# A change to a kernel

A Trainium2 kernel in raw Bass. Each change is traced through the code before it is run; then its result is given, and at the end why.

## The inputs

From the reference program:

~~~python
kernel_name = 'mk_xattn_ffn_d1_seqx_r2_2a6144'
~~~

The reference program's inputs, by name, type and shape:

~~~text
x: float32 [1, 4096, 512]
ctx_1024: float32 [1, 3202, 512]
L0_xattn_Wk: float32 [512, 512]
L0_xattn_Wv: float32 [512, 512]
L0_xattn_bv: float32 [512]
L0_xattn_Wq: float32 [512, 512]
L0_xattn_bq: float32 [512]
L0_xattn_Wo: float32 [512, 512]
L0_xattn_bo: float32 [512]
L0_ffn_w_router: float32 [512, 16]
L0_ffn_w_fc: float32 [16, 512, 256]
L0_ffn_w_gate: float32 [16, 512, 256]
L0_ffn_w_proj: float32 [16, 256, 512]
~~~

## The kernel

This version passes the check below. Parts that the changes do not touch are left out, as marked.

~~~python
from contextlib import ExitStack
import concourse.bass as bass
from concourse import mybir
ALU = mybir.AluOpType
ACT = mybir.ActivationFunctionType
AX_X = mybir.AxisListType.X
F32, F16, BF16, I32 = mybir.dt.float32, mybir.dt.float16, mybir.dt.bfloat16, mybir.dt.int32
P = 128
EPS = 1e-5
XN_S = 2.0 ** 10
W_S = 2.0 ** 10
CTX_S = 2.0 ** 7
# ... lines 13 to 23 left out
def build(nc, x, ctx_in, Wk, Wv, bv, Wq, bq, Wo, bo, w_router, w_fc, w_gate, w_proj, out):
    _, T, D = x.shape
    S = ctx_in.shape[1]
# ... lines 27 to 30 left out
    NK = S // P
    TAIL = S - NK * P
    CAP = 2 * T // E
    SM = float(D) ** -0.5
    assert D == 512 and 0 < TAIL <= 2 and CAP == 512 and NK % G4 == 1 and H == 2 * P
# ... lines 36 to 46 left out
    with ExitStack() as whole:
        def sem(name):
            return whole.enter_context(nc.semaphore(name))
        def sb(name, shape, dt, ctx=whole):
            return ctx.enter_context(nc.sbuf_tensor(name, shape, dt))
# ... lines 52 to 54 left out
        bo_row = sb("bo_row", [P, D], F32)
# ... lines 56 to 67 left out
        with ExitStack() as attn:
# ... lines 69 to 71 left out
            v_tail = sb("v_tail", [P, TAIL, D], F32, attn)
# ... lines 73 to 82 left out
def setup(nc, v):
    sb, sem = v["sb"], v["sem"]
    x_t, ctx2, tbl_dram, TW, y_dram, T = (v[n] for n in ("x_t", "ctx2", "tbl_dram", "TW", "y_dram", "T"))
    Wk, Wv, bv, Wq, bq, Wo, bo = (v[n] for n in ("Wk", "Wv", "bv", "Wq", "bq", "Wo", "bo"))
    D, S, KT, G4, NK, TAIL, E, CAP = (v[n] for n in ("D", "S", "KT", "G4", "NK", "TAIL", "E", "CAP"))
    ident, nhalf, bo_row, s_const = (v[n] for n in ("ident", "nhalf", "bo_row", "s_const"))
    ident16, id_rdy = v["ident16"], v["id_rdy"]
    kT, vv, v_tail = v["kT"], v["vv"], v["v_tail"]
# ... lines 91 to 93 left out
    with ExitStack() as c:
# ... lines 95 to 104 left out
        cT_tail = sb("cT_tail", [P, 2 * KT, TAIL], F16, c)
# ... lines 106 to 122 left out
        tail_f = raw_f[0:TAIL, 2:4, :].rearrange("p k h -> p (k h)")
        cT_wide = vv[:, NK - 2:NK].rearrange("p n h d -> p (n h d)")[:, 0:2 * KT * TAIL * P]\
# ... lines 125 to 162 left out
        with nc.Block() as block:
# ... lines 164 to 186 left out
            def _(pool):
# ... lines 188 to 195 left out
                pool.tensor_copy(cT_wide, cT_tail[:].rearrange("p k t -> p (k t)").unsqueeze(2)
                                 .to_broadcast([P, 2 * KT * TAIL, P])).then_inc(tl_put, 1)
# ... lines 198 to 210 left out
                pool.tensor_copy(cT[:, NC % 2, :, P:P + TAIL], cT_tail[:]).then_inc(tl_put, 1)
            @block.scalar
            def _(act):
# ... lines 214 to 217 left out
                def ctx_high(n):
# ... lines 219 to 221 left out
                    act.activation(c16[:, n % 2, 0:D], c_raw[:, n % G4, :], ACT.Copy, scale=CTX_S).then_inc(c_hi, 1)
                def query_high(t):
# ... lines 224 to 226 left out
                    act.activation(q16[:, 0:D], xqs[:], ACT.Copy, scale=XN_S).then_inc(x_hi, 1)
                def item_high(n, kind, j, cols=512):
# ... lines 229 to 231 left out
                    act.activation(out, item_bank(i)[:, 0:cols], ACT.Copy, scale=1.0 / W_S).then_inc(i_hi, 1)
                def turned(kind, n):
# ... lines 234 to 237 left out
                    act.activation(turned_to(kind, n), turn[0][:].rearrange("p (q c) -> p q c", c=P),
                                   ACT.Copy).then_inc(t_act, 1)
                act.wait_ge(s_const, 5)
                act.activation(ident16[:], ident[:], ACT.Copy).then_inc(id_rdy, 1)
                for u in range(KT):
                    act.wait_ge(wo_pe, u + 1)
                    act.activation(woT[:, u, :], bank[u][:], ACT.Copy).then_inc(wo_sb, 1)
                act.wait_ge(tl_t, 1)
                act.activation(cT_tail[:, 0:KT, :], bank[3][:, 0:KT * TAIL].rearrange("p (t c) -> p t c", c=TAIL),
                               ACT.Copy, scale=CTX_S).then_inc(tl_hi, 1)
                for u in range(KT):
                    act.wait_ge(w_pe, u + 1)
                    act.activation(g_w[:, u, 0, :], g_bank[u][:], ACT.Copy, scale=W_S).then_inc(w_hi, 1)
# ... lines 251 to 256 left out
                for u in range(KT):
                    act.wait_ge(w_pe, KT + u + 1)
                    act.activation(m_w[:, u, 0, :], m_bank[u][:], ACT.Copy, scale=W_S).then_inc(w_hi, 1)
                turned("c", 2)
                act.wait_ge(bo_pe, 1)
                act.activation(bo_row[:], bo_bank[:], ACT.Copy).then_inc(bo_done, 1)
                for i in range(TAIL):
                    act.wait_ge(vt_pe, i + 1)
                    act.activation(v_tail[:, i, :], vt_bank[i][:], ACT.Copy, scale=1.0 / W_S).then_inc(vt_out, 1)
# ... lines 266 to 283 left out
                for k in range(KT):
                    item_high(NC, "k", k, P + TAIL)
# ... lines 286 to 289 left out
            def _(dve):
# ... lines 291 to 319 left out
                dve.tensor_tensor(bo_s[:], bo_s[:], bo_c[:], ALU.add)
# ... lines 321 to 331 left out
                for k in range(KT):
                    dve.tensor_scalar(w_q[:, k, :], w_q[:, k, :], wq_m[:, k:k + 1], None, ALU.add).then_inc(wq_rdy, 1)
                dve.wait_ge(tl_hi, 1)
                dve.scalar_tensor_tensor(out=cT_tail[:, KT:2 * KT, :],
                                         in0=bank[3][:, 0:KT * TAIL].rearrange("p (t c) -> p t c", c=TAIL),
                                         scalar=CTX_S, in1=cT_tail[:, 0:KT, :],
                                         op0=ALU.mult, op1=ALU.subtract).then_inc(tl_lo, 1)
                def query(t, k):
                    if k == 0:
# ... lines 341 to 345 left out
                        dve.tensor_scalar(var_e[:], mv[:, 1:2], EPS, None, ALU.add).then_inc(ve_ready, 1)
# ... lines 347 to 387 left out
                for k in range(KT):
                    item_low(NC, "k", k, P + TAIL)
                item_low(NC, "v", 0)
            @block.tensor
            def _(pe):
                def own_bank(i):
# ... lines 394 to 396 left out
                    elif 4 <= i < 4 + TAIL:
# ... lines 398 to 440 left out
                for u in range(KT):
# ... lines 442 to 447 left out
                    if u == 0:
                        pe.wait_ge(s_small, 48)
                        for t in range(KT):
                            last = pe.transpose(bank[3][:, t * TAIL:(t + 1) * TAIL], tail_f[:, t * P:(t + 1) * P],
                                                ident[0:TAIL, 0:TAIL])
# ... lines 453 to 473 left out
                for i in range(TAIL):
                    if i:
                        pe.wait_ge(w_lo, KT + 1)
                    for t in range(KT):
                        last = three_passes(pe, vt_bank[i][:],
                                            (cT_wide[:, t * TAIL + i, :], cT_wide[:, (KT + t) * TAIL + i, :]),
# ... lines 480 to 492 left out
                pe.wait_ge(tl_put, 2)
                for k in range(KT):
                    keys(NC, k, P + TAIL)
                values(NC, 0)
def wait_for(engine, semaphore, n):
    if not isinstance(n, int) or n > 0:
        engine.wait_ge(semaphore, n)
def attend(nc, v):
    sb, sem = v["sb"], v["sem"]
    x_t, y_dram, rows_dram, w_router = (v[n] for n in ("x_t", "y_dram", "rows_dram", "w_router"))
    blocks_q, blocks_r = v["blocks_q"], v["blocks_r"]
    tbl_dram, TW = v["tbl_dram"], v["TW"]
    D, S, KT, NT, NK, TAIL, E, CAP, SM = (v[n] for n in ("D", "S", "KT", "NT", "NK", "TAIL", "E", "CAP", "SM"))
    ident, nhalf, bo_row = (v[n] for n in ("ident", "nhalf", "bo_row"))
    kT, vv, v_tail = v["kT"], v["vv"], v["v_tail"]
    qt, q_in, xq, xqs, q16, xrT = v["qt"], v["q_in"], v["xq"], v["xqs"], v["q16"], v["xrT"]
    raw_g, raw_f, raw_p, wg_in, wf_in, wp_in = (v[n] for n in ("raw_g", "raw_f", "raw_p", "wg_in", "wf_in", "wp_in"))
    w_gate, w_fc, w_proj, ident16, id_rdy = (v[n] for n in ("w_gate", "w_fc", "w_proj", "ident16", "id_rdy"))
    R12, PP, P12, OH2, tot1 = (v[n] for n in ("R12", "PP", "P12", "OH2", "tot1"))
    CH = 4
    NCH = -(-NK // CH)
    chunk = [(CH * c, min(CH * (c + 1), NK)) for c in range(NCH)]
    groups = ((0, 2 * CH), (2 * CH, 4 * CH), (4 * CH, NK))
    NG = len(groups)
    SKIP = float(1 << 20)
    BL = 32
    NB = P // BL
    assert TAIL == 2
    def group_of(tile):
        return [a <= tile < b for a, b in groups].index(True)
    with ExitStack() as c_:
        def buf(name, shape, dt):
            return sb(name, shape, dt, c_)
        s_T = [buf(f"s_T{b}", [P, NK, P], F32) for b in range(2)]
        pT = [buf(f"pT{b}", [P, 2, NK, P], F16) for b in range(2)]
        rm = buf("rm", [P, CH, P], F32)
        rm1 = buf("rm1", [P, P], F32)
        mx = buf("mx", [P, 1], F32)
        diag = buf("diag", [P, P], F32)
        m_b = buf("m_b", [P, P], F32)
        ones_f = buf("ones_f", [P, P], F32)
        e_bias = buf("e_bias", [P, 1], F32)
# ... lines 535 to 541 stand in the diff
        sum1 = buf("sum1", [P, P], F32)
        rs_v = buf("rs_v", [P, 1], F32)
        rinv = buf("rinv", [P, 1], F32)
        x_in = buf("x_in", [P, D], F32)
        xb = buf("xb", [P, D], F32)
        x1 = buf("x1", [P, D], F32)
        xs2 = buf("xs2", [P, D], F32)
        row16 = buf("row16", [P, 2 * D], F16)
        q_bl = buf("q_bl", [P, 2 * D], F16)
        w_r16 = buf("w_r16", [P, KT, 2, E], F16)
        st6 = buf("st6b", [P, 6], F32)
        mv = buf("mvb", [P, 2], F32)
        var_e = buf("var_eb", [P, 1], F32)
        rstd = buf("rstdb", [P, 1], F32)
        st_q = buf("st_q", [P, 6], F32)
        mv_q = buf("mv_q", [P, 2], F32)
        var_q = buf("var_q", [P, 1], F32)
        rstd_q = buf("rstd_q", [P, 1], F32)
        shift_q = buf("shift_q", [P, 1], F32)
        w_r = buf("w_r", [P, KT, E], F32)
        rev = buf("rev", [P, E], F32)
        lg = buf("lg", [P, E], F32)
        hit = buf("hit", [P, E], F32)
        lg2 = buf("lg2", [P, E], F32)
        m12 = buf("m12", [P, 2], F32)
        r12 = buf("r12", [P, 2], F32)
        negm = buf("negm", [P, 1], F32)
        rex = buf("rex", [P, E], F32)
        oh = buf("oh", [P, 2, E], BF16)
        acc_oh = buf("acc_oh", [P, 2, E], BF16)
        before = buf("before", [P, P], BF16)
        ones_b = buf("ones_b", [P, P], BF16)
        sel = buf("sel", [P, 2, E], F32)
        sg = buf("sg", [P, 2], F32)
        off = buf("off", [P, 2], F32)
        ia = buf("ia", [P, 2], F32)
        ib = buf("ib", [P, 2], F32)
        ic = buf("ic", [P, 2], F32)
        idf = buf("idf", [P, 2], F32)
        idx = buf("idx", [P, 2], I32)
        tok_all = buf("tok_all", [P, NT, 2], F32)
        tok = buf("tok", [P, 2, TW], F32)
        s_exp = buf("s_exp", [P, 1], F32)
        e_two = buf("e_two", [P, 1], F32)
        sc = [c_.enter_context(nc.psum_tensor(f"sc{i}", [P, 512], F32)) for i in range(3)]
        acc = c_.enter_context(nc.psum_tensor("acc", [P, 512], F32))
        ps_m = c_.enter_context(nc.psum_tensor("ps_m", [P, 512], F32))
        ps_x = c_.enter_context(nc.psum_tensor("ps_x", [P, 512], F32))
        ps_y = c_.enter_context(nc.psum_tensor("ps_y", [P, 512], F32))
        turn = c_.enter_context(nc.psum_tensor("turn", [P, 2 * KT, P], F16))
        a_const = sem("a_const")
        a_wr = sem("a_wr")
        sc_pe = sem("sc_pe")
        sc_cp = sem("sc_cp")
        rm_rdy, mx_pe, dg_rdy, mb_pe, mb_rdy = sem("rm_rdy"), sem("mx_pe"), sem("dg_rdy"), sem("mb_pe"), sem("mb_rdy")
        st_rdy, pt_rdy = sem("st_rdy"), sem("pt_rdy")
        sub_rdy, ex_rdy = sem("sub_rdy"), sem("ex_rdy")
        p_hi, p_lo = sem("p_hi"), sem("p_lo")
        pv_part = sem("pv_part")
# ... lines 601 to 607 stand in the diff
        x1_out = sem("x1_out")
        mv_rdy = sem("mv_rdy")
        rs_rdy = sem("rs_rdy")
        xs_rdy = sem("xs_rdy")
        xs_hi = sem("xs_hi")
        xs_lo = sem("xs_lo")
        wr_hi = sem("wr_hi")
        wr_lo = sem("wr_lo")
        lg_pe = sem("lg_pe")
        oh_rdy = sem("oh_rdy")
        rx_done = sem("rx_done")
        pos_pe = sem("pos_pe")
        idx_rdy = sem("idx_rdy")
        scat = sem("scat")
        r_out = sem("r_out")
        tot_pe = sem("tot_pe")
        q_ld = sem("q_ld")
        q_var = sem("q_var")
        q_rstd = sem("q_rstd")
        q_xs = sem("q_xs")
        q_hi = sem("q_hi")
        q_lo = sem("q_lo")
        with nc.Block() as block:
            @block.sync
            def _(sp):
                def load_xq(t):
                    wait_for(sp, q_xs, t - 2)
                    sp.dma_start(xq[:], x_t[bass.ds(t, 1)].rearrange("a p c -> p (a c)")).then_inc(q_ld, 16)
                def load_x(t):
                    sp.dma_start(x_in[:], x_t[bass.ds(t, 1)].rearrange("a p c -> p (a c)")).then_inc(x_ld, 16)
                def store_x1(t):
                    sp.wait_ge(x1_rdy, t + 1)
                    sp.dma_start(y_dram[bass.ds(P * t, P), :], x1[:]).then_inc(x1_out, 16)
                def store_rows(t):
                    sp.wait_ge(xs_lo, t + 1)
                    sp.dma_start(rows_dram[bass.ds(P * t, P), :], row16[:]).then_inc(r_out, 16)
                def blocks_in(dest, blocks, done):
                    for i in range(NB):
                        sp.dma_start(dest[BL * i:BL * (i + 1)].rearrange("d k (g c) -> d k g c", c=BL),
                                     blocks.rearrange("(g d) (k i c) -> i d k g c", d=BL, i=NB, c=BL)[i]).then_inc(done, 16)
                def turn_query(t):
                    sp.wait_ge(qb_rdy, t - 1)
# ... lines 650 to 658 left out
                def step(t, post, more_x, more_q, turn_q):
                    if post:
                        store_x1(t - 1)
                        store_rows(t - 1)
                    if more_q:
                        load_xq(t + 3)
                    if turn_q:
                        turn_query(t + 2)
                    if more_x:
                        sp.wait_ge(xb_rdy, t + 1)
                        load_x(t + 1)
                step(0, False, True, True, True)
                step(1, True, True, True, True)
                with sp.Fori(2, NT - 3) as t:
                    step(t, True, True, True, True)
                step(NT - 3, True, True, False, True)
                step(NT - 2, True, True, False, False)
                step(NT - 1, True, False, False, False)
                store_x1(NT - 1)
                store_rows(NT - 1)
                sp.wait_ge(x1_out, 16 * NT)
                sp.wait_ge(r_out, 16 * NT)
                sp.wait_ge(q_in, 16 * NB * (NT - 2))
            @block.gpsimd
            def _(pool):
                pool.memset(before[:], 1.0).then_inc(a_const, 1)
                pool.memset(ones_b[:], 1.0).then_inc(a_const, 1)
                pool.memset(acc_oh[:], 0.0).then_inc(a_const, 1)
                pool.memset(sg[:, 0:1], 1.0).then_inc(a_const, 1)
                pool.memset(sg[:, 1:2], -1.0).then_inc(a_const, 1)
                pool.memset(off[:, 0:1], float(E * CAP)).then_inc(a_const, 1)
                pool.memset(off[:, 1:2], float(2 * E * CAP + CAP - 1)).then_inc(a_const, 1)
                pool.iota(rev[:], [[-1, E]], base=E, channel_multiplier=0,
                          allow_small_or_imprecise_dtypes=True).then_inc(a_const, 1)
                pool.memset(tok[:], 0.0).then_inc(a_const, 1)
                pool.iota(tok_all[:], [[P, NT], [0, 2]], base=0, channel_multiplier=1,
                          allow_small_or_imprecise_dtypes=True).then_inc(a_const, 1)
                pool.memset(ones_f[:], 1.0).then_inc(a_const, 1)
                pool.memset(e_bias[:], PR_LN * LN2).then_inc(a_const, 1)
                pool.wait_ge(a_const, 12)
                pool.affine_select(out=before[:], in_=before[:], compare_op=ALU.is_gt, fill=0.0, base=0,
                                   pattern=[[1, P]], channel_multiplier=-1).then_inc(a_const, 1)
# ... lines 701 to 712 stand in the diff
                def scatter(t):
                    wait_for(pool, scat, 32 * t)
                    pool.wait_ge(idx_rdy, t + 1)
                    pool.tensor_tensor(idf[:], ia[:], ic[:], ALU.add)
                    pool.tensor_copy(tok[:, :, 0], tok_all[:, bass.ds(t, 1), :].rearrange("p a k -> p (a k)"))
                    pool.tensor_copy(tok[:, :, 1], P12[:, bass.ds(t, 1), :].rearrange("p a k -> p (a k)"))
                    pool.drain()
                    pool.tensor_copy(idx[:], idf[:])
                    pool.drain()
                    for k in range(2):
                        pool.indirect_dma_start(tbl_dram, bass.IndirectOffsetOnAxis(ap=idx[:, k:k + 1], axis=0),
                                                tok[:, k, :], None, bounds_check=2 * E * CAP - 1,
                                                oob_is_err=False).then_inc(scat, 16)
                def deviation_q(t):
                    pool.wait_ge(q_var, t - 1)
                    pool.tensor_tensor(rstd_q[:], var_q[:], nhalf[:], ALU.pow)
                    pool.drain()
                    pool.tensor_tensor(mr_q[:], mv_q[:, 0:1], rstd_q[:], ALU.mult)
                    pool.drain()
                    pool.tensor_tensor(shift_q[:], ones_f[:, 0:1], mr_q[:], ALU.subtract).then_inc(q_rstd, 1)
                def sums(t, h):
                    for c in range(1, NCH):
                        a, b = chunk[c]
                        pool.wait_ge(ex_rdy, NG * t + group_of(a) + 1)
                        before_it = s_T[h][:, 0:CH, :] if c == 1 else sum4[:, 0:b - a, :]
                        pool.tensor_tensor(sum4[:, 0:b - a, :], before_it, s_T[h][:, a:b, :], ALU.add)
                        pool.drain()
                    pool.tensor_tensor(sum4[:, 0:2, :], sum4[:, 0:2, :], sum4[:, 2:4, :], ALU.add)
                    pool.drain()
                    wait_for(pool, rs_pe, t)
                    pool.tensor_tensor(sum1[:], sum4[:, 0, :], sum4[:, 1, :], ALU.add).then_inc(sum_rdy, 1)
                def step(t, h, post, more, more_q, placed=True):
                    if post:
                        deviation(t - 1)
                    if more_q:
# ... lines 748 to 756 stand in the diff
                with pool.Fori(1, NT // 2 - 1) as m:
                    for h in range(2):
                        step(2 * m + h, h, True, True, True)
                step(NT - 2, 0, True, True, False)
                step(NT - 1, 1, True, False, False)
                scatter(NT - 2)
                deviation(NT - 1)
                scatter(NT - 1)
                pool.wait_ge(scat, 32 * NT)
            @block.scalar
            def _(act):
                def copied(t, h, c):
                    a, b = chunk[c]
                    act.wait_ge(sc_pe, NCH * t + c + 1)
                    if not isinstance(t, int) or t > 1:
                        act.wait_ge(p_lo, NG * (t - 2) + group_of(a) + 1)
                        act.wait_ge(sum_rdy, t - 1)
                    act.activation(s_T[h][:, a:b, :].rearrange("p k c -> p (k c)"), sc[c % 3][:, 0:(b - a) * P],
                                   ACT.Copy).then_inc(sc_cp, 1)
                def tail_exp(t):
                    act.wait_ge(st_rdy, t + 1)
                    wait_for(act, rinv_rdy, t)
                    act.activation(p_tail[:], s_tail[:], ACT.Exp, bias=e_bias[:], scale=SM / (XN_S * CTX_S)).then_inc(pt_rdy, 1)
                def exponentials(t, h, g):
                    a, b = groups[g]
                    act.wait_ge(sub_rdy, NG * t + g + 1)
                    act.activation(s_T[h][:, a:b, :], s_T[h][:, a:b, :], ACT.Exp, bias=e_bias[:],
                                   scale=SM / (XN_S * CTX_S)).then_inc(ex_rdy, 1)
                def high(t, h, g):
                    a, b = groups[g]
                    act.wait_ge(ex_rdy, NG * t + g + 1)
                    if not isinstance(t, int) or t > 1:
                        act.wait_ge(pv_part, NG * (t - 2) + g + 1)
                    act.activation(pT[h][:, 0, a:b, :], s_T[h][:, a:b, :], ACT.Copy).then_inc(p_hi, 1)
                def rows_high(t):
                    act.wait_ge(mv_rdy, t + 1)
                    wait_for(act, r_pe, t)
                    act.activation(xs2[:], x1[:], ACT.Identity, bias=neg_mean[:]).then_inc(xs_rdy, 1)
                    act.wait_ge(xs_rdy, t + 1)
# ... lines 796 to 806 stand in the diff
                    act.activation(xrT[:], turn[:], ACT.Copy).then_inc(r_in, 1)
                def router_sum(t):
                    act.wait_ge(oh_rdy, t + 1)
                    act.activation(rex[:], lg[:], ACT.Exp, bias=negm[:],
                                   accum_out=s_exp[:])
                    act.activation(e_two[:], m12[:, 1:2], ACT.Exp, bias=negm[:]).then_inc(rx_done, 1)
                def query_high(t):
                    act.wait_ge(q_rstd, t - 1)
                    wait_for(act, qb_rdy, t - 2)
                    act.activation(xqs[:], xq[:], ACT.Identity, bias=shift_q[:], scale=rstd_q[:]).then_inc(q_xs, 1)
                    act.wait_ge(q_xs, t - 1)
                    act.activation(q16[:, 0:D], xqs[:], ACT.Copy, scale=XN_S).then_inc(q_hi, 1)
                def step(t, h, post, more, more_q, copies=True, placed=True):
                    for c in range(NCH if more and copies else 0):
                        copied(t + 1, 1 - h, c)
                        if c == 3 and post and placed:
                            router_sum(t - 2)
                        if c == 2 and post:
                            rows_high(t - 1)
                        if c == 4 and more_q:
                            query_high(t + 2)
# ... lines 828 to 842 stand in the diff
                    if post and not more:
                        router_sum(t - 1)
                    if more:
                        high(t + 1, 1 - h, 2)
                act.wait_ge(a_wr, 16)
                act.activation(w_r16[:, :, 0, :], w_r[:], ACT.Copy, scale=W_S).then_inc(wr_hi, 1)
                act.wait_ge(a_const, 13)
                for c in range(NCH):
                    copied(0, 0, c)
                for c in range(3):
                    copied(1, 1, c)
                tail_exp(0)
                exponentials(0, 0, 0)
                copied(1, 1, 3)
                high(0, 0, 0)
                exponentials(0, 0, 1)
                copied(1, 1, 4)
                high(0, 0, 1)
                exponentials(0, 0, 2)
                copied(1, 1, 5)
                high(0, 0, 2)
                copied(1, 1, 6)
                query_high(2)
                step(0, 0, False, True, True, False)
                step(1, 1, True, True, True, placed=False)
                with act.Fori(1, NT // 2 - 1) as m:
                    for h in range(2):
                        step(2 * m + h, h, True, True, True)
                step(NT - 2, 0, True, True, False)
                step(NT - 1, 1, True, False, False)
                rows_high(NT - 1)
                rows_turned(NT - 1)
                router_sum(NT - 1)
                act.wait_ge(rx_done, NT)
            @block.vector
            def _(dve):
                def maximum(t, h, c):
                    a, b = chunk[c]
                    if c:
                        dve.drain()
                        dve.wait_ge(sc_cp, NCH * t + c + 1)
                        so_far = s_T[h][:, 0:CH, :] if c == 1 else rm[:, 0:b - a, :]
                        dve.tensor_tensor(rm[:, 0:b - a, :], so_far, s_T[h][:, a:b, :], ALU.max)
                def shift(t, h, more_q):
                    dve.drain()
                    dve.tensor_tensor(rm[:, 0:2, :], rm[:, 0:2, :], rm[:, 2:4, :], ALU.max)
                    dve.drain()
                    dve.tensor_tensor(rm1[:], rm[:, 0, :], rm[:, 1, :], ALU.max).then_inc(rm_rdy, 1)
                    dve.wait_ge(mx_pe, t + 1)
                    dve.reduce_max(mx[:], ps_x[:, 0:P + TAIL], AX_X)
                    dve.drain()
                    dve.tensor_scalar(diag[:], ident[:], mx[:], None, ALU.mult).then_inc(dg_rdy, 1)
                    wait_for(dve, pt_rdy, t)
                    dve.tensor_scalar(s_tail[:], ps_x[:, P:P + TAIL], mx[:], None, ALU.subtract).then_inc(st_rdy, 1)
                    if more_q:
                        query_blocks(t + 1)
                    dve.wait_ge(mb_pe, t + 1)
                    dve.tensor_copy(m_b[:], ps_y[:, 0:P]).then_inc(mb_rdy, 1)
                    dve.drain()
                    for g, (a, b) in enumerate(groups):
                        dve.tensor_tensor(s_T[h][:, a:b, :], s_T[h][:, a:b, :], m_b[:].unsqueeze(1).to_broadcast([P, b - a, P]),
                                          ALU.subtract).then_inc(sub_rdy, 1)
                def low(t, h, g):
                    a, b = groups[g]
                    dve.wait_ge(p_hi, NG * t + g + 1)
                    dve.tensor_tensor(pT[h][:, 1, a:b, :], s_T[h][:, a:b, :], pT[h][:, 0, a:b, :], ALU.subtract).then_inc(p_lo, 1)
                def inverse(t):
                    dve.wait_ge(pt_rdy, t + 1)
                    dve.tensor_tensor(rs_v[:], p_tail[:, 0:1], p_tail[:, 1:2], ALU.add)
                    dve.drain()
                    dve.wait_ge(rs_pe, t + 1)
                    dve.tensor_tensor(rs_v[:], ps_y[:, P:P + 1], rs_v[:], ALU.add)
                    dve.drain()
                    dve.tensor_scalar(rs_v[:], rs_v[:], CTX_S, None, ALU.mult)
# ... lines 917 to 930 stand in the diff
                    dve.drain()
                    dve.bn_aggr(mv[:], st6[:])
                    dve.drain()
                    dve.tensor_scalar(neg_mean[:], mv[:, 0:1], -1.0, None, ALU.mult)
                    dve.tensor_scalar(var_e[:], mv[:, 1:2], EPS, XN_S ** -2, ALU.add, ALU.mult).then_inc(mv_rdy, 1)
                def rows_low(t):
                    dve.wait_ge(xs_hi, t + 1)
                    dve.scalar_tensor_tensor(out=row16[:, D:2 * D], in0=xs2[:], scalar=rstd[:], in1=row16[:, 0:D],
                                             op0=ALU.mult, op1=ALU.subtract).then_inc(xs_lo, 1)
                def query_blocks(t):
                    dve.transpose(q_bl[:], q16[:]).then_inc(qb_rdy, 1)
                def choose(k, logits):
                    dve.reduce_max(m12[:, k:k + 1], logits[:], AX_X)
                    dve.drain()
                    dve.scalar_tensor_tensor(out=hit[:], in0=logits[:], scalar=m12[:, k:k + 1], in1=rev[:],
                                             op0=ALU.is_equal, op1=ALU.mult)
                    dve.drain()
                    dve.reduce_max(r12[:, k:k + 1], hit[:], AX_X)
                    dve.drain()
                    return dve.tensor_scalar(oh[:, k, :], rev[:], r12[:, k:k + 1], None, ALU.is_equal)
                def route(t):
                    wait_for(dve, rx_done, t)
                    dve.wait_ge(lg_pe, t + 1)
                    dve.tensor_scalar(lg2[:], ps_m[:, 0:E], 1.0 / (XN_S * W_S), None, ALU.mult)
                    dve.drain()
                    dve.scalar_tensor_tensor(out=lg[:], in0=ps_m[:, E:2 * E], scalar=1.0 / (XN_S * W_S), in1=lg2[:],
                                             op0=ALU.mult, op1=ALU.add)
                    dve.drain()
                    choose(0, lg)
                    dve.tensor_scalar(negm[:], m12[:, 0:1], -1.0, None, ALU.mult)
                    dve.drain()
                    dve.scalar_tensor_tensor(out=lg2[:], in0=oh[:, 0, :], scalar=-1e30, in1=lg[:],
                                             op0=ALU.mult, op1=ALU.add)
                    dve.drain()
                    choose(1, lg2).then_inc(oh_rdy, 1)
                    dve.tensor_copy(R12[:, bass.ds(t, 1), :].rearrange("p a k -> p (a k)"), r12[:])
                def place(t):
                    p_1, p_2 = (P12[:, bass.ds(t, 1), k:k + 1].rearrange("p a k -> p (a k)") for k in range(2))
                    dve.wait_ge(rx_done, t + 1)
                    dve.reciprocal(p_1, s_exp[:])
                    dve.drain()
                    dve.tensor_tensor(p_2, e_two[:], p_1, ALU.mult)
# ... lines 973 to 975 left out
                    dve.tensor_tensor(acc_oh[:], acc_oh[:], oh[:], ALU.add)
                    dve.tensor_copy(OH2[:, bass.ds(t, 1), :].rearrange("p a e -> p (a e)"), oh[:, 1, :])
                    dve.scalar_tensor_tensor(out=ia[:], in0=r12[:], scalar=-float(CAP), in1=off[:],
                                             op0=ALU.mult, op1=ALU.add)
                    dve.drain()
                    dve.reduce_sum(ib[:], sel[:], AX_X)
                    dve.drain()
                    dve.tensor_copy(PP[:, bass.ds(t, 1), :].rearrange("p a k -> p (a k)"), ib[:])
                    dve.tensor_scalar(ic[:], ib[:], float(CAP), SKIP, ALU.is_ge, ALU.mult)
                    dve.tensor_tensor(ib[:], ib[:], sg[:], ALU.mult)
                    dve.drain()
                    dve.tensor_tensor(ia[:], ia[:], ib[:], ALU.add).then_inc(idx_rdy, 1)
                def query(t, c):
                    if c == 3:
                        wait_for(dve, q_xs, t - 2)
                        dve.wait_ge(q_ld, 16 * (t - 1))
                        dve.bn_stats(st_q[:], xq[:])
                        dve.drain()
                        dve.bn_aggr(mv_q[:], st_q[:])
                        dve.drain()
                        dve.tensor_scalar(var_q[:], mv_q[:, 1:2], EPS, None, ALU.add).then_inc(q_var, 1)
                    if c == 5:
                        dve.wait_ge(q_hi, t - 1)
                        dve.scalar_tensor_tensor(out=q16[:, D:2 * D], in0=xqs[:], scalar=XN_S, in1=q16[:, 0:D],
                                                 op0=ALU.mult, op1=ALU.subtract).then_inc(q_lo, 1)
                def step(t, h, post, more, more_q, placed=True):
                    if post:
                        residual(t - 1)
                    for c in range(NCH if more else 0):
                        maximum(t + 1, 1 - h, c)
                        if c == 0 and post and placed:
                            route(t - 2)
                        if c == 5 and post and placed:
                            place(t - 2)
                        if c == 2 and post:
                                rows_low(t - 1)
                        if more_q:
                            query(t + 2, c)
                    if not more:
                        route(t - 2)
                        place(t - 2)
                        rows_low(t - 1)
# ... lines 1018 to 1023 stand in the diff
                        low(t + 1, 1 - h, g)
                dve.wait_ge(wr_hi, 1)
                dve.scalar_tensor_tensor(out=w_r16[:, :, 1, :], in0=w_r[:], scalar=W_S, in1=w_r16[:, :, 0, :],
                                         op0=ALU.mult, op1=ALU.subtract).then_inc(wr_lo, 1)
                dve.wait_ge(a_const, 13)
                for c in range(NCH):
                    maximum(0, 0, c)
                shift(0, 0, False)
                for c in range(NCH):
                    maximum(1, 1, c)
                    query(2, c)
                    if c > 3:
# ... lines 1036 to 1041 stand in the diff
                with dve.Fori(1, NT // 2 - 1) as m:
                    for h in range(2):
                        step(2 * m + h, h, True, True, True)
                step(NT - 2, 0, True, True, False)
                step(NT - 1, 1, True, False, False)
                place(NT - 2)
                residual(NT - 1)
                rows_low(NT - 1)
                route(NT - 1)
                place(NT - 1)
                dve.wait_ge(tot_pe, 1)
                dve.tensor_copy(tot1[:], ps_y[:, 0:E])
            @block.tensor
            def _(pe):
                def query_of(t):
                    return xrT if isinstance(t, int) and t == 1 else qt
                def scores(t, c):
                    a, b = chunk[c]
                    q_t = query_of(t)
                    if c == 0 and (not isinstance(t, int) or t > 1):
                        pe.wait_ge(q_in, 16 * NB * (t - 1))
                    wait_for(pe, sc_cp, NCH * t + c - 2)
                    for n in range(a, b):
                        for k in range(KT):
                            keys_high, keys_low = (kT[:, h * KT + k, n * P:(n + 1) * P] for h in range(2))
                            last = three_passes(pe, sc[c % 3][:, (n - a) * P:(n - a + 1) * P], (keys_high, keys_low),
                                                (q_t[:, k, :], q_t[:, KT + k, :]), k == 0, k == KT - 1)
                    last.then_inc(sc_pe, 1)
                def tail_scores(t):
                    q_t = query_of(t)
                    wait_for(pe, st_rdy, t)
                    for k in range(KT):
                        three_passes(pe, ps_x[:, P:P + TAIL], (q_t[:, k, :], q_t[:, KT + k, :]),
                                     (kT[:, k, NK * P:S], kT[:, KT + k, NK * P:S]), k == 0, k == KT - 1)
                def greatest(t):
                    pe.wait_ge(rm_rdy, t + 1)
                    pe.transpose(ps_x[:, 0:P], rm1[:], ident[:]).then_inc(mx_pe, 1)
                def spread(t):
                    pe.wait_ge(dg_rdy, t + 1)
                    wait_for(pe, rinv_rdy, t)
                    pe.matmul(ps_y[:, 0:P], ones_f[:], diag[:], start=True, stop=True).then_inc(mb_pe, 1)
                def row_sum(t):
                    pe.wait_ge(sum_rdy, t + 1)
# ... lines 1085 to 1092 left out
                def times_values(t, h, post, more):
                    wait_for(pe, x1_rdy, t)
                    ends = [b - 1 for a, b in groups]
                    for k in range(NK):
                        for g, (a, b) in enumerate(groups):
                            if k == a:
                                pe.wait_ge(p_lo, NG * t + g + 1)
                        last = three_passes(pe, acc[:], (pT[h][:, 0, k, :], pT[h][:, 1, k, :]),
                                            (vv[:, k, 0, :], vv[:, k, 1, :]), k == 0, k == NK - 1)
                        if k in ends:
                            last.then_inc(pv_part, 1)
# ... lines 1104 to 1109 left out
                        if post and k == (2 if more else 8):
                            rows_T(t - 1)
                        if post and k == 16:
                            logits(t - 1)
                        if post and not more and k == NK - 1:
# ... lines 1115 to 1130 left out
                def step(t, h, post, more, placed=True):
# ... lines 1132 to 1139 left out
                    times_values(t, h, post, more)
# ... lines 1141 to 1165 left out
def experts(nc, v):
    sb, sem = v["sb"], v["sem"]
# ... lines 1168 to 1170 left out
    D, KT, NT, E, CAP, H = (v[n] for n in ("D", "KT", "NT", "E", "CAP", "H"))
# ... lines 1172 to 1179 left out
    with ExitStack() as c_:
        def buf(name, shape, dt):
            return sb(name, shape, dt, c_)
# ... lines 1183 to 1247 left out
        with nc.Block() as block:
# ... lines 1249 to 1285 left out
            def _(pool):
# ... lines 1287 to 1298 left out
                def scatter(e):
                    for j in range(J):
                        wait_for(pool, o_out[j], 16 * e)
                    for j in range(J):
                        pool.wait_ge(o_ev, J * e + j + 1)
                        pool.indirect_dma_start(y_dram, bass.IndirectOffsetOnAxis(ap=sidx[:, e, j:j + 1], axis=0),
                                                o_sb[:, e % 2, j, :], None, bounds_check=Y_LAST + E - 1, oob_is_err=True,
                                                compute_op=ALU.add).then_inc(o_out[j], 16)
# ... lines 1307 to 1317 left out
            def _(act):
                def gf_high(e, b):
                    wait_for(act, u_pe, 4 * (e - 1))
                    act.wait_ge(wg_in, 16 * (e + 1))
                    act.activation(wg[:, b, :, 0, :], raw_g[:], ACT.Copy, scale=W_S).then_inc(wgh, 1)
                    act.wait_ge(wf_in, 16 * (e + 1))
                    act.activation(wf[:, b, :, 0, :], raw_f[:], ACT.Copy, scale=W_S).then_inc(wgh, 1)
                def p_high(e, b):
                    wait_for(act, o_pe, J * (e - 1))
                    act.wait_ge(wp_in, 16 * (e + 1))
                    act.activation(wp[:, b, :, 0, :], raw_p[:], ACT.Copy, scale=W_S).then_inc(wph, 1)
                def gate_tanh(e, h):
                    act.wait_ge(u_pe, 4 * e + 2 * h + 1)
                    wait_for(act, h_rdy, 2 * e)
                    act.activation(th[:, h, :], pg[2 * h][:], ACT.Tanh, scale=0.5 / (XN_S * W_S)).then_inc(th_rdy, 1)
                def rows_T(e, j, b):
                    act.wait_ge(tp_pe, J * e + j + 1)
                    act.activation(xT[:, b, j].rearrange("p h k c -> p (h k c)"), tp[j % 2][:],
                                   ACT.Copy).then_inc(xt_act, 1)
                def out_rows(e, j, b, bank=None):
# ... lines 1338 to 1340 left out
                    act.activation(o_sb[:, b, j, :], (bank or po[j % 2])[:], ACT.Copy, scale=p_now[:, b, j:j + 1]).then_inc(o_ev, 1)
# ... lines 1342 to 1374 left out
                for i in range(NT // 8):
                    act.wait_ge(wt_pe, i + 1)
                    act.activation(wT[:, 8 * i:8 * (i + 1), :], tp[i % 2][0:3 * Q, :].rearrange("e (n c) -> e n c", c=P),
                                   ACT.Copy).then_inc(wt_sb, 1)
                act.wait_ge(last_in, 48)
                act.activation(last_h[:], last_o[:], ACT.Copy, scale=LAST_S).then_inc(last_hi, 1)
                act.wait_ge(last_hi, 1)
                for i in (0, 2):
                    act.activation(last_3[Q * i:Q * (i + 1), :], last_h[Q * i:Q * (i + 1), :], ACT.Copy).then_inc(last_hi, 1)
# ... lines 1384 to 1389 left out
            def _(dve):
# ... lines 1391 to 1402 left out
                def hidden(e, h, b):
                    dve.wait_ge(th_rdy, 2 * e + h + 1)
                    dve.scalar_tensor_tensor(out=hf[:, h, :], in0=th[:, h, :], scalar=1.0, in1=pg[2 * h][:],
                                             op0=ALU.add, op1=ALU.mult)
# ... lines 1407 to 1422 left out
                def table(lower, up, out):
# ... lines 1424 to 1430 left out
                    dve.tensor_tensor(out[:], grow[:], low, ALU.add)
# ... lines 1432 to 1435 left out
                dve.tensor_scalar(s_row[:], rr[:], float(Y_PAD), None, ALU.add)
# ... lines 1437 to 1442 left out
                dve.tensor_tensor(s_row[:], s_row[:], g_tok[:], ALU.add)
                dve.drain()
                dve.tensor_tensor(e_row[:], e_row[:], s_row[:], ALU.subtract)
                dve.tensor_scalar(cmp[:], g_p[:], -1.0, 1.0, ALU.mult, ALU.add)
# ... lines 1447 to 1450 left out
                dve.tensor_tensor(s_row[:], s_row[:], e_row[:], ALU.add)
                dve.tensor_tensor(g_p[:], g_p[:], cmp[:], ALU.add)
# ... lines 1453 to 1462 left out
                dve.tensor_tensor(tsel[:], tsel[:], PP[:, :, 1], ALU.add)
# ... lines 1464 to 1473 left out
                dve.tensor_tensor(w_ov[:], w_ov[:], w_two[:], ALU.add)
# ... lines 1475 to 1508 left out
                for t in range(NT):
# ... lines 1510 to 1512 left out
                    dve.scalar_tensor_tensor(out=y_sb[:, t, :], in0=pg[t % 4][:], scalar=1.0 / (OV_S * LAST_S),
                                             in1=y_sb[:, t, :], op0=ALU.mult, op1=ALU.add).then_inc(y_add, 1)
# ... lines 1515 to 1620 left out
~~~

## The check

Each version is built for the chip and then run in the instruction-level simulator with its race detector on. The run must end, and the outputs must be finite and agree with the reference within bounds. A version can fail by a data race, a semaphore race, a deadlock, NaN or inf, wrong values, a read of memory that it has not written, or a refusal by the build. The simulator fills memory that was never written with NaN and refuses most reads of bytes that still belong to an earlier tile.

## Change 1, to the kernel above

~~~diff
--- before.py
+++ after.py
@@ -535,7 +535,6 @@
         s_tail = buf("s_tail", [P, TAIL], F32)
         p_tail = buf("p_tail", [P, TAIL], F32)
         p_rel = buf("p_rel", [P, TAIL], F32)
-        v_rel = buf("v_rel", [P, TAIL, D], F32)
         neg_mean = buf("neg_mean", [P, 1], F32)
         mr_q = buf("mr_q", [P, 1], F32)
         sum4 = buf("sum4", [P, CH, P], F32)
@@ -601,7 +600,7 @@
         sum_rdy, rs_pe = sem("sum_rdy"), sem("rs_pe")
         r_pe, r_in = sem("r_pe"), sem("r_in")
         qb_rdy, qb_out = sem("qb_rdy"), sem("qb_out")
-        rinv_rdy, vr_rdy = sem("rinv_rdy"), sem("vr_rdy")
+        rinv_rdy = sem("rinv_rdy")
         x_ld = sem("x_ld")
         xb_rdy = sem("xb_rdy")
         x1_rdy = sem("x1_rdy")
@@ -701,12 +700,7 @@
                 def add_bias(t):
                     pool.wait_ge(x_ld, 16 * (t + 1))
                     wait_for(pool, x1_rdy, t)
-                    pool.tensor_tensor(xb[:], x_in[:], bo_row[:], ALU.add)
-                    for i in range(TAIL):
-                        pool.drain()
-                        pool.wait_ge(vr_rdy, TAIL * t + i + 1)
-                        added = pool.tensor_tensor(xb[:], xb[:], v_rel[:, i, :], ALU.add)
-                    added.then_inc(xb_rdy, 1)
+                    pool.tensor_tensor(xb[:], x_in[:], bo_row[:], ALU.add).then_inc(xb_rdy, 1)
                 def deviation(t):
                     pool.wait_ge(mv_rdy, t + 1)
                     pool.tensor_tensor(rstd[:], var_e[:], nhalf[:], ALU.pow).then_inc(rs_rdy, 1)
@@ -748,9 +742,9 @@
                         deviation_q(t + 2)
                     if post and placed:
                         scatter(t - 2)
+                    add_bias(t)
                     if more:
                         sums(t + 1, 1 - h)
-                    add_bias(t)
                 sums(0, 0)
                 step(0, 0, False, True, True)
                 step(1, 1, True, True, True, False)
@@ -796,11 +790,6 @@
                     act.wait_ge(rs_rdy, t + 1)
                     wait_for(act, r_out, 16 * t)
                     act.activation(row16[:, 0:D], xs2[:], ACT.Copy, scale=rstd[:]).then_inc(xs_hi, 1)
-                def tail_values(t):
-                    act.wait_ge(rinv_rdy, t + 1)
-                    wait_for(act, xb_rdy, t)
-                    for i in range(TAIL):
-                        act.activation(v_rel[:, i, :], v_tail[:, i, :], ACT.Copy, scale=p_rel[:, i:i + 1]).then_inc(vr_rdy, 1)
                 def rows_turned(t):
                     act.wait_ge(r_pe, t + 1)
                     wait_for(act, lg_pe, t)
@@ -828,15 +817,13 @@
                     if post and not more:
                         router_sum(t - 2)
                         rows_high(t - 1)
-                        tail_values(t)
+                    if post:
+                        rows_turned(t - 1)
                     if more:
-                        tail_values(t)
                         tail_exp(t + 1)
                         exponentials(t + 1, 1 - h, 0)
                         exponentials(t + 1, 1 - h, 1)
                         high(t + 1, 1 - h, 0)
-                    if post:
-                        rows_turned(t - 1)
                     if more:
                         exponentials(t + 1, 1 - h, 2)
                         high(t + 1, 1 - h, 1)
@@ -917,14 +904,18 @@
                     dve.drain()
                     dve.reciprocal(rinv[:], rs_v[:])
                     dve.drain()
-                    wait_for(dve, vr_rdy, TAIL * t)
                     dve.tensor_scalar(p_rel[:], p_tail[:], rinv[:], None, ALU.mult).then_inc(rinv_rdy, 1)
-                def residual(t):
-                    dve.wait_ge(pv_part, NG * (t + 1))
+                def tails(t):
                     dve.wait_ge(xb_rdy, t + 1)
                     wait_for(dve, x1_out, 16 * t)
                     wait_for(dve, xs_rdy, t)
-                    dve.scalar_tensor_tensor(out=x1[:], in0=acc[:], scalar=rinv[:], in1=xb[:],
+                    for i in range(TAIL):
+                        dve.scalar_tensor_tensor(out=x1[:], in0=v_tail[:, i, :], scalar=p_rel[:, i:i + 1],
+                                                 in1=x1[:] if i else xb[:], op0=ALU.mult, op1=ALU.add)
+                        dve.drain()
+                def residual(t):
+                    dve.wait_ge(pv_part, NG * (t + 1))
+                    dve.scalar_tensor_tensor(out=x1[:], in0=acc[:], scalar=rinv[:], in1=x1[:],
                                              op0=ALU.mult, op1=ALU.add).then_inc(x1_rdy, 1)
                     dve.drain()
                     dve.bn_stats(st6[:], x1[:])
@@ -1018,6 +1009,7 @@
                     inverse(t)
                     if more:
                         shift(t + 1, 1 - h, more_q)
+                    tails(t)
                     if not more:
                         route(t - 1)
                     for g in range(NG if more else 0):
@@ -1036,6 +1028,7 @@
                         low(0, 0, c - 4)
                 inverse(0)
                 shift(1, 1, True)
+                tails(0)
                 for g in range(NG):
                     low(1, 1, g)
                 step(1, 1, True, True, True, False)
~~~

### Trace

1. Hunks in order.
 - Buffers: `v_rel` [P, 2, 512] F32 goes, freeing 4096 bytes per partition.
 - Semaphores: `vr_rdy` goes.
 - Pool `add_bias`: one add into `xb`, then `xb_rdy`.
 - Pool `step`: `add_bias(t)` now precedes `sums(t + 1)`.
 - Act: `tail_values` goes.
 - Act `step`: `rows_turned(t - 1)` moves ahead of `tail_exp(t + 1)`.
 - Vector `inverse`: the `vr_rdy` wait goes. New `tails(t)` waits on `xb_rdy`, `x1_out` and `xs_rdy`, then writes `x1` from `v_tail`, `p_rel` and `xb`. `residual` loses those waits and reads `x1` instead of `xb`.
 - Vector `step`: `tails(t)` follows `inverse` and the conditional `shift`.
 - Vector prologue: `tails(0)` follows `shift(1, 1, True)`.

2. Removed names. The printed users of `vr_rdy` and `v_rel` were `add_bias`, `tail_values` and `inverse`, and all three drop them. `p_rel` was read by Act after `act.wait_ge(rinv_rdy, t + 1)`. Its reader is now the vector engine itself, so that cross-engine wait no longer stands between write and read.

3. `xb`, write after read. Does `add_bias(t)` overwrite `xb` while `tails(t-1)` still reads it? It waits `x1_rdy >= t`, incremented by `residual(t-1)`, which comes after `tails(t-1)` with `dve.drain()` after each tail operation. For t=0 there is no earlier reader. For t=1, `x1_rdy >= 1` follows `tails(0)`. That orders the rewrite.

4. `x_in`. The next load waits `sp.wait_ge(xb_rdy, t + 1)`, and the increment sits on the only remaining reader of `x_in`. Closed.

5. `x1`, write after read. `tails(t)` writes `x1` earlier than `residual(t)` did. Earlier readers are the store of t-1, closed by `x1_out >= 16*t`; `rows_high(t-1)`, closed by `xs_rdy >= t`; and `bn_stats` on the same engine, followed by drains in `residual(t-1)`. With t=1 the values are 16 and 1, which are exactly the completion of the first store and first read. The second tail operation reads and writes `x1` in place after a drain, and the final `residual` reads it after another drain.

6. Operands. `scalar_tensor_tensor` takes `v_tail[:, i, :]` and `x1` or `xb`, all [P, 512] F32 in SBUF from partition 0, with a [P, 1] pointer scalar. `residual` has one PSUM input, `acc`. `v_tail` is written in setup under `vt_out`. Nothing illegal here.

7. Pool order: can `add_bias(t)` ahead of `sums(t+1)` close a cycle? At t=0 it needs only the first `x` load, and `tails(0)` needs `xb_rdy >= 1`. At t=1, `deviation(0)` already waits `mv_rdy >= 1`, which follows `x1_rdy`, so `add_bias(1)` adds no new vector dependency. It needs `x_ld >= 32`, from `load_x(1)` after `xb_rdy >= 1` and the query turn, whose `qb_rdy >= 1` comes from `shift(1, 1, True)`, ahead of `tails(0)`. A middle trip t=10 is alike: `scatter(8)` needs `idx_rdy >= 9` from `place(8)` at c=5, before `tails(10)`. At NT-1, `load_x(NT-1)` is issued in the sync step NT-2. No cycle appears.

8. Act order: `rows_turned(t-1)` needs `r_pe >= t`, from `rows_T(t-1)` at k=2 of `times_values(t)`, or k=8 in the last step. Those need `p_lo` up to 3t+1 or 3t+2, produced by `low(t, g)` in the preceding vector step, plus `x1_rdy >= t`. Neither needs the Act instructions now placed after it. Lines 1104-1109 and 1132-1139 of the PE stream are left out; the printed waits show no cycle. `lg_pe >= t-1` comes from the preceding step's `logits`.

9. `tails(t)` ahead of `low(t+1, g)`: `xs_rdy >= t` comes from `rows_high(t-1)` at c=2 in Act step t, before its `rows_turned`. `x1_out >= 16*t` comes from the store at the start of sync step t. Both can proceed without `low(t+1)`, so `high(t+1, ...)` and `low` follow.

10. `p_rel`, read after write. The writer is the last instruction of `inverse`: `dve.tensor_scalar(p_rel[:], p_tail[:], rinv[:], None, ALU.mult).then_inc(rinv_rdy, 1)`. The reader is `scalar=p_rel[:, i:i + 1]` in `tails`. What lies between them?
 - Prologue: `inverse(0)`, `shift(1, 1, True)`, `tails(0)`. `shift` begins with `dve.drain()`. Ordered.
 - Middle, t=10: `if more:` is true, so `shift(11, ...)` supplies the drain. Ordered.
 - t=NT-2: `more` is True, likewise.
 - t=NT-1: `step(NT - 1, 1, True, False, False)` has `more` False. `shift` is skipped, and `tails(NT-1)` follows `inverse(NT-1)` directly. `inverse` has no drain after the `p_rel` write, and `tails` has none before its first operation.

11. Could the three waits in the last trip order it indirectly? `xb_rdy >= NT` comes from `add_bias(NT-1)`, which waits `x_ld` and `x1_rdy >= NT-1`; that value was reached at the start of the same vector step, before `inverse(NT-1)`. `x1_out >= 16*(NT-1)` is the store of row block NT-2, gated by the same `x1_rdy`. `xs_rdy >= NT-1` is `rows_high(NT-2)`. None derives from `rinv_rdy` reaching NT. All three can be satisfied before the `p_rel` write is issued.

12. Does queue order alone suffice? The Trainium skill's VectorE page says the automatic pipeline flush does not make a same-engine read after write safe. It records a [P, 1] statistic, used as the next operation's per-partition scalar, being read stale when no semaphore separates the two. This is that shape: a tiny [P, 2] result consumed at once as a pointer scalar. The second tail operation has a drain before it; the first, reading `p_rel[:, 0:1]`, does not.

13. Remaining places. `rinv` is drained before the `p_rel` operation and is read in `residual` after the tail drains. `p_rel` rewritten by `inverse(t+1)` follows the drains in `tails(t)`. `tail_exp(t+1)` still waits `rinv_rdy >= t+1` before overwriting `p_tail`.

14. Forecast. Buffer reuse and wait order hold on the printed lines. The one fault is in the last vector step, where the `p_rel` write and the first `tails` read are unordered because the drain lived inside the skipped `shift`. It depends on program structure rather than on a rare schedule, so the race detector should report a data race on `p_rel`.

Verdict before the run: it fails with a data race (chance of passing: 9 in 100).

### Result

The version failed with a data race.

~~~text
RaceCondition: Single-core race (core 0)
READ(p_rel) without proper synchronization with prior op WRITE(p_rel) which is DVE instruction #1983, but this READ is only synchronized with DVE instructions through #1982.
Prior Instruction I-3348 : DVE TensorScalarPtr out=[dt.float32@p_rel_set:[[2, 128], [1, 2]]] in=[dt.float32@p_tail_set:[[2, 128], [1, 2]], dt.float32@rinv_set:[[1, 128], [1, 1]]] op0=AluOpType.mult reverse0=False op1=AluOpType.bypass reverse1=False apply_transpose=False is_tensor_scalar_addr=False is_scalar_tensor_tensor=False is_tensor_tensor_scan=False negate_second_output=False  update:S[rinv_rdy]++1
Current Instruction I-3352 : DVE TensorScalarPtr wait:S[xs_rdy]>=31 out=[dt.float32@x1_set:[[512, 128], [1, 512]]] in=[dt.float32@v_tail_set:[[1024, 128], [1, 512]], dt.float32@p_rel_set:[[2, 128], [1, 1]], dt.float32@xb_set:[[512, 128], [1, 512]]] op0=AluOpType.mult reverse0=False op1=AluOpType.add reverse1=False apply_transpose=False is_tensor_scalar_addr=False is_scalar_tensor_tensor=True is_tensor_tensor_scan=False negate_second_output=False 
~~~

## Trying a fix

Steps 10 to 12 found it: the write of `p_rel`, DVE #1983, is the last line of `inverse`. The read, I-3352, is the first operation of `tails`, and its `xs_rdy` wait for 31 gives t = 31, the last step, where `shift` is skipped. `tails` needs its own drain.

~~~diff
--- before.py
+++ after.py
@@ -907,4 +907,5 @@
                     dve.tensor_scalar(p_rel[:], p_tail[:], rinv[:], None, ALU.mult).then_inc(rinv_rdy, 1)
                 def tails(t):
+                    dve.drain()
                     dve.wait_ge(xb_rdy, t + 1)
                     wait_for(dve, x1_out, 16 * t)
~~~

The drain stands between the `p_rel` write and its first reader on every path, including the last step. It waits only for earlier vector work, so it adds no dependency between engines and no count or buffer changes. The later operations of `tails` and `residual` are already drained apart. The remaining risk is a fault after the last `tails`, hidden so far, or one resting on left-out PE lines; the printed waits show none. Chance of passing: 93 in 100.

The patched version passed the check.

The run confirms that no second fault lay behind the `p_rel` race in the simulator; the patched version was not run on a chip. The patch cures the fault. On trips that call `shift`, its opening drain already covered `p_rel`, so the new one there only makes `tails` wait for the subtractions that end `shift`. A drain right after the `p_rel` write in `inverse` would also close the fault.

## Why change 1 failed

The deciding rule, in the message and in the Trainium skill's VectorE page, is that issue order does not make a same-engine read after write safe. Before the change the reader was ScalarE, behind `act.wait_ge(rinv_rdy, t + 1)`. By that page's trn2 measurement a chip can be harmed too: the first tail term of the last 128 rows could use an old `p_rel` (not run).

The trace in hindsight. Steps 10 to 12 decided it, and they hold. Step 8 says that lines of the PE stream are left out, so its claim of no cycle rested on the printed waits. The pass settles that doubt for the simulator, along with the reordered `add_bias` and the earlier writes to `x1` in steps 3 to 9, since the patched version keeps them all.

To carry over. When a consumer moves onto its producer's engine and loses a semaphore wait, check every call, the last one with its conditional blocks skipped included, for a drain or a wait on that producer between the write and the read.
